# A change to a kernel

A Trainium2 kernel in Tile. Each change is traced through the code before it is run; then its result is given, and at the end why.

## The inputs

From the reference program:

~~~python
kernel_name = 'mk_macaron_d4_jaxref_r8_82cc13'
~~~

The reference program's inputs, by name, type and shape:

~~~text
L0_attn_x: float32 [2, 512, 256]
L0_attn_q_w: float32 [256, 256]
L0_attn_k_w: float32 [256, 256]
L0_attn_v_w: float32 [256, 256]
L0_attn_g_w: float32 [256, 256]
L0_attn_out_w: float32 [256, 256]
L0_attn_fc1_w: float32 [256, 1024]
L0_attn_fc1_b: float32 [1024]
L0_attn_fc2_w: float32 [1024, 256]
L0_attn_fc2_b: float32 [256]
L0_attn_retn_norm_w: float32 [256]
L0_attn_final_norm_w: float32 [256]
L0_ffn_wg_router: float32 [32, 256]
L0_ffn_w_gate: float32 [32, 256, 176]
L0_ffn_w_up: float32 [32, 256, 176]
L0_ffn_w_down: float32 [32, 176, 256]
L0_ffn_ws_gate: float32 [256, 352]
L0_ffn_ws_up: float32 [256, 352]
L0_ffn_ws_down: float32 [352, 256]
L1_attn_Wq: float32 [256, 256]
L1_attn_bq: float32 [256]
L1_attn_Wk: float32 [256, 256]
L1_attn_bk: float32 [256]
L1_attn_Wv: float32 [256, 256]
L1_attn_bv: float32 [256]
L1_attn_Wo: float32 [256, 256]
L1_attn_bo: float32 [256]
L1_attn_Wi: float32 [256, 1]
L1_attn_bi: float32 [1]
L1_ffn_weight: float32 [256, 256]
L1_ffn_bias: float32 [256]
L2_attn_W_in: float32 [256, 1288]
L2_attn_conv_w: float32 [768, 4]
L2_attn_conv_b: float32 [768]
L2_attn_dt_bias: float32 [8]
L2_attn_A_log: float32 [8]
L2_attn_D_param: float32 [8]
L2_attn_norm_w: float32 [512]
L2_attn_W_out: float32 [512, 256]
L2_ffn_wg: float32 [256, 8]
L2_ffn_W: float32 [8, 256, 256]
L2_ffn_b: float32 [8, 256]
L3_attn_in_proj_w: float32 [256, 8512]
L3_attn_conv_w: float32 [4352, 4]
L3_attn_conv_b: float32 [4352]
L3_attn_dt_bias: float32 [64]
L3_attn_A_log: float32 [64]
L3_attn_D_param: float32 [64]
L3_attn_norm_w: float32 [4096]
L3_attn_out_proj_w: float32 [4096, 256]
L3_ffn_gate_w: float32 [8, 256]
L3_ffn_w1: float32 [8, 256, 176]
L3_ffn_w2: float32 [8, 176, 256]
L3_ffn_w3: float32 [8, 256, 176]
L3_ffn_sw1: float32 [256, 176]
L3_ffn_sw2: float32 [176, 256]
L3_ffn_sw3: float32 [256, 176]
~~~

## The kernel

This version passes the check below. Parts that the changes do not touch are left out, as marked.

~~~python
from contextlib import ExitStack, contextmanager, nullcontext
from itertools import groupby
import numpy as np
import concourse.bass as bass
import concourse.tile as tile
from concourse import mybir
F32 = mybir.dt.float32
AF = mybir.ActivationFunctionType
ALU = mybir.AluOpType
AX = mybir.AxisListType
I32 = mybir.dt.int32
PSUM = bass.MemoryType.PSUM
DRAM = bass.MemoryType.DRAM
P = 128
B, S, D = 2, 512, 256
T = B * S
NC = T // P
CB = S // P
KD = D // P
# ... lines 20 to 57 left out
        rows = [(base[:, None, :] * g[:, :, None]).reshape(S, D) for g in (qf, kf)]
# ... lines 59 to 62 left out
class Net:
    def __init__(self, ctx, tc, a, out):
        self.ctx, self.tc, self.nc, self.a, self.out = ctx, tc, tc.nc, a, out
        self.keep = ctx.enter_context(tc.tile_pool(name="keep", bufs=1))
        self.wpool = ctx.enter_context(tc.tile_pool(name="weights", bufs=5))
# ... lines 68 to 78 left out
        self.ident = self.c["ident"]
        self.ones = self.c["le"][:, P : 2 * P]
        self.eps = self.keep.tile([P, 1], F32, name="eps")
        nc.vector.memset(self.eps, EPS)
    def w(self, name):
        return self.wpool.tile([P, WCOLS], F32, tag="w", name=name)
# ... lines 85 to 92 left out
    def evac(self, out, in_):
        self.turn ^= 1
        if self.turn:
            self.nc.vector.tensor_copy(out, in_)
        else:
            self.nc.scalar.copy(out, in_)
    def rsqrt(self, out, in_, scale=1.0):
        self.nc.scalar.activation(out, in_, AF.Sqrt, bias=self.eps, scale=scale)
        self.nc.vector.reciprocal(out, out)
# ... lines 102 to 104 left out
                ps = psum.tile([P, S], F32, tag="mm", name="ps_tr")
# ... lines 106 to 126 left out
        xT = es.enter_context(self.tc.tile_pool(name="xT", bufs=1)).tile([P, KD, T], F32, name="xT")
        with self.tc.tile_pool(name="ln", bufs=1) as p:
# ... lines 129 to 135 left out
        self.rsqrt(r, r, scale=1.0 / D)
# ... lines 137 to 141 left out
        gt = pool.tile([P, NC, e], F32, name="tk_gt")
# ... lines 143 to 160 left out
        ps = psum.tile([P, NC, e], F32, tag="mm", name="ps_lg")
# ... lines 162 to 173 left out
        ps = psum.tile([P, KD, e], F32, tag="mm", name="ps_rt")
# ... lines 175 to 194 left out
        acc = [psA.tile([P, 2, D], F32, tag="acc", name=f"acc{i}") for i in range(2)]
        def front(gv, uv, bw):
            pg = psM.tile([P, S], F32, tag="mm", name="pg")
            pu = psM.tile([P, S], F32, tag="mm", name="pu")
# ... lines 199 to 227 left out
        ct = pool.tile([8, groups, T], F32, name="combT")
        for g in range(groups):
            for half in range(B):
                ps = psum.tile([8, S], F32, tag="mm", name="ps_ct")
# ... lines 232 to 237 left out
    def slot_lists(self, sb, tp, psM, mask, e, n, cap, r):
# ... lines 239 to 242 left out
        GE = P // HI
        NG = e // GE
        pre = tp.tile([P, NC + 1, e], F32, name="sl_pre")
# ... lines 246 to 248 left out
        pos = psM.tile([P, NC + 1, e], F32, tag="mm", name="ps_pos")
        nc.tensor.matmul(pos, self.ones, pre, start=True, stop=False, skip_group_check=True)
# ... lines 251 to 285 left out
            ps = psM.tile([P, GE, LO], F32, tag="mm", name="ps_sl")
# ... lines 287 to 296 left out
        pt = psM.tile([P, nt], F32, tag="mm", name="ps_slt")
# ... lines 298 to 305 left out
    def experts_sparse(self, ew, ps, xes, table, rows, lists, w, ex, f, tiles, per):
        nc = self.nc
        get, put = lists
        FH = f // 2
# ... lines 310 to 384 left out
        units = [(e, tiles[i : i + 2]) for e in ex for i in range(0, len(tiles), 2)]
        N = len(units)
        st, held = {}, {}
        def fetch(n):
            e, js = units[n]
            if e not in held:
                held[e] = load(e)
            st[n] = [held[e], gather(n, e, js)]
# ... lines 393 to 408 left out
    def moe(self, pre, names, E, F, K, FS, PER, tiles, cap, r, scores, scale):
        nc, tc, a = self.nc, self.tc, self.a
        router, wg, wu, wd, sg, su, sd = (a[pre + n] for n in names)
        RW = D + E
        with ExitStack() as es:
# ... lines 414 to 417 left out
            rows = self.dram.tile([r * T, D], F32, name="rows")
# ... lines 419 to 427 left out
            with ExitStack() as fs:
                psA = fs.enter_context(tc.tile_pool(name="f0a", bufs=2, space=PSUM))
                psM = fs.enter_context(tc.tile_pool(name="f0m", bufs=4, space=PSUM))
                psL = fs.enter_context(tc.tile_pool(name="f0l", bufs=2, space=PSUM))
                xT = fs.enter_context(tc.tile_pool(name="xT", bufs=1)).tile([P, KD, T], F32, name="xT")
                work = fs.enter_context(tc.tile_pool(name="f0w", bufs=2))
                sb = fs.enter_context(tc.tile_pool(name="f0", bufs=1))
                with tc.tile_pool(name="ln", bufs=1) as lp:
# ... lines 436 to 463 left out
            with tc.tile_pool(name="f0y", bufs=3) as yp:
                for c in range(NC):
                    y = yp.tile([P, K, D], F32, tag="y8", name="y8")
                    nc.sync.dma_start(y, rv[c, :, :K, :])
                    xc = self.x[:, c, :]
# ... lines 469 to 492 left out
    def l0_attn(self):
        nc, tc, a = self.nc, self.tc, self.a
        pre = "L0_attn_"
        HQ = 32
        NQ = P // HQ
        NG = NH // NQ
        assert NQ == NG
        with ExitStack() as es:
            sb = es.enter_context(tc.tile_pool(name="a0", bufs=1))
            wk = es.enter_context(tc.tile_pool(name="a0w", bufs=2))
            psS = es.enter_context(tc.tile_pool(name="a0s", bufs=1, space=PSUM))
            psM = es.enter_context(tc.tile_pool(name="a0m", bufs=3, space=PSUM))
# ... lines 505 to 515 left out
            nw, fw = self.col(pre + "retn_norm_w", D), self.col(pre + "final_norm_w", D)
# ... lines 517 to 520 left out
            for i in range(2):
                ts.append(sb.tile([P, 2, NH, HQ], F32, name=f"t{i}"))
                nc.gpsimd.memset(ts[i], 0.0)
            for i in range(4):
                vas.append(sb.tile([P, NH, HQ], F32, name=f"va{i}"))
                nc.gpsimd.memset(vas[i], 0.0)
                nc.gpsimd.memset(vas[i][:, :, DH : DH + 1], 1.0)
            for i in range(3):
                kvs.append(sb.tile([P, NG, P], F32, name=f"kv{i}"))
                nc.gpsimd.memset(kvs[i], 0.0)
            h0 = sb.tile([P, NC, D], F32, name="h0")
# ... lines 532 to 549 left out
            def norm(c):
# ... lines 551 to 557 left out
                pt = psM.tile([P, KD, P], F32, tag="mm", name="pt_h")
# ... lines 559 to 564 left out
            def project(c):
                cc, hT = c % CB, S_[c].pop("hT")
                pq = psM.tile([P, 2 * D], F32, tag="mm", name="pq")
                for k in range(KD):
                    nc.tensor.matmul(pq, hT[:, k, :], w1[:, k, 0:2, :], start=(k == 0), stop=(k == KD - 1))
                pv = psM.tile([P, 2, D], F32, tag="mm", name="pv")
                for k in range(KD):
                    nc.tensor.matmul(pv, hT[:, k, :], w1[:, k, 2:4, :], start=(k == 0), stop=(k == KD - 1))
                raw = wk.tile([P, 2 * D], F32, tag="raw", name="raw")
                nc.scalar.copy(raw, pq)
                t1 = wk.tile([P, 2 * D], F32, tag="t1", name="t1")
                t2 = wk.tile([P, 2 * D], F32, tag="t2", name="t2")
                raw2 = raw.rearrange("p (n two) -> p n two", two=2)
                sn2 = tab[:, cc, 1, :].rearrange("p (n two) -> p n two", two=2)
                t22 = t2.rearrange("p (n two) -> p n two", two=2)
                for i in range(2):
                    nc.gpsimd.tensor_tensor(t22[:, :, i], raw2[:, :, 1 - i], sn2[:, :, i], ALU.mult)
                nc.vector.tensor_tensor(t1, pq, tab[:, cc, 0, :], ALU.mult)
                t = ts[c % 2]
                nc.vector.tensor_tensor(
                    t.rearrange("p s h d -> p (s h) d")[:, :, 0:DH],
                    t1.rearrange("p (h d) -> p h d", d=DH),
                    t2.rearrange("p (h d) -> p h d", d=DH),
                    ALU.add,
                )
                va = vas[c % 4]
                nc.scalar.copy(va[:, :, 0:DH], pv[:, 0, :].rearrange("p (h d) -> p h d", h=NH))
                sg = wk.tile([P, D], F32, tag="sg", name="sg", bufs=5)
                nc.scalar.activation(sg, pv[:, 1, :], AF.Silu)
                S_[c].update(t=t, va=va, sg=sg)
            def turn(c):
                cc, t, va = c % CB, S_[c].pop("t"), S_[c]["va"]
                for n, name in ((1, "kT"), (0, "qT")):
                    pt = psM.tile([P, NG, P], F32, tag="mm", name="pt_" + name)
# ... lines 599 to 606 left out
                    pk = psM.tile([P, NG, P], F32, tag="mm", name="pkv")
# ... lines 608 to 636 left out
            def values(c):
                s = S_[c]
                cc, va, sT, qT = c % CB, s.pop("va"), s.pop("sT"), s.pop("qT")
                po = psS.tile([P, NG, P], F32, tag="o", name="po")
                for g in range(NG):
                    for r in range(NQ):
                        nc.tensor.matmul(
# ... lines 644 to 648 left out
                            skip_group_check=True,
                        )
                if cc > 0:
                    for g in range(NG):
                        nc.tensor.matmul(
# ... lines 654 to 658 left out
                            skip_group_check=True,
# ... lines 660 to 662 left out
            def gate(c):
                s = S_[c]
                oT, sg = s.pop("oT"), s.pop("sg")
                pt = psM.tile([P, NG, P], F32, tag="mm", name="pt_o")
# ... lines 667 to 671 left out
                sq = wk.tile([P, NH, DH], F32, tag="sq", name="sq")
# ... lines 673 to 688 left out
            def turn_back(c):
                od = S_[c].pop("od")
                pt = psM.tile([P, KD, P], F32, tag="mm", name="pt_d")
# ... lines 692 to 695 left out
            ssq = sb.tile([P, NC], F32, name="ssq")
            def out(c):
                odT = S_[c].pop("odT")
                pw = psM.tile([P, D], F32, tag="mm", name="pw")
                for k in range(KD):
                    nc.tensor.matmul(pw, odT[:, k, :], w1[:, k, 4, :], start=(k == 0), stop=(k == KD - 1))
                xc, hc = self.x[:, c, :], h0[:, c, :]
                nc.vector.tensor_tensor(hc, hc, pw, ALU.add)
                sq = wk.tile([P, D], F32, tag="hn", name="hsq")
# ... lines 705 to 708 left out
            def mlp_in(b):
# ... lines 710 to 717 left out
                for k in range(KD):
                    pt = psM.tile([P, CB, P], F32, tag="mm", name="pt_m")
# ... lines 720 to 722 left out
            def mlp_up(b, fs):
                if b not in gTs:
                    gTs[b] = wk.tile([P, NF, S], F32, tag="gT", name="gT", bufs=1)
                for f in fs:
                    pf = psS.tile([P, S], F32, tag=f"s{f % 4}", name="pf")
# ... lines 728 to 732 left out
            def mlp_down(b, cs):
                for cc in cs:
                    c = b * CB + cc
                    py = psS.tile([P, D], F32, tag=f"s{cc % 4}", name="py")
# ... lines 737 to 769 left out
    def l1_weights(self):
        nc, tc = self.nc, self.tc
        with tc.tile_pool(name="f1keep", bufs=1) as keep:
            self.bwT = keep.tile([P, KD, D], F32, name="bwT")
            self.hb = self.row("L1_ffn_bias", pool=keep)
            with tc.tile_pool(name="f1p", bufs=1) as sb, tc.tile_pool(name="f1pm", bufs=2, space=PSUM) as psM:
# ... lines 776 to 787 left out
                    ps = psM.tile([P, D], F32, tag="mm", name="ps_bw")
# ... lines 789 to 793 left out
    def l1_ffn(self):
        nc, tc = self.nc, self.tc
        with ExitStack() as es:
            psM = es.enter_context(tc.tile_pool(name="f1m", bufs=8, space=PSUM))
            xT = self.layernorm_T(es, psM)
            nc.vector.tensor_tensor(self.x, self.x, self.hb.unsqueeze(1).to_broadcast([P, NC, D]), ALU.add)
            for c in range(NC):
                ps = psM.tile([P, D], F32, tag="mm", name="ps_y")
# ... lines 802 to 806 left out
    def l1_attn(self):
        nc, tc, a = self.nc, self.tc, self.a
        pre = "L1_attn_"
# ... lines 810 to 813 left out
        with ExitStack() as es:
            psS = es.enter_context(tc.tile_pool(name="a1s", bufs=1, space=PSUM))
            psM = es.enter_context(tc.tile_pool(name="a1m", bufs=2, space=PSUM))
            sb = es.enter_context(tc.tile_pool(name="a1", bufs=1))
            wt = self.w("w4")[:, : KD * 4 * D].rearrange("p (k n d) -> p k n d", k=KD, n=4)
# ... lines 819 to 824 left out
            before = sb.tile([P, CB, S], F32, name="before")
# ... lines 826 to 830 left out
            xT = sb.tile([P, KD, T], F32, name="xT")
            self.transpose_tokens(xn, xT, psM)
            nc.vector.tensor_tensor(self.x, self.x, bo.unsqueeze(1).to_broadcast([P, NC, D]), ALU.add)
            pi = psM.tile([P, NC], F32, tag="mm", name="pi")
# ... lines 835 to 853 left out
                pb = psM.tile([P, S], F32, tag="mm", name="pb")
# ... lines 855 to 884 left out
                    pq = psM.tile([P, S], F32, tag="mm", name="pq")
# ... lines 886 to 897 left out
            for b in range(B):
                px = psM.tile([P, KD + 1, P], F32, tag="mm", name="px")
# ... lines 900 to 919 left out
                pk = psM.tile([P, KD, P], F32, tag="mm", name="pk")
                for m in range(KD):
                    for k in range(KD):
                        nc.tensor.matmul(
                            pk[:, m, :],
                            wt[:, k, 1, m * P : (m + 1) * P],
# ... lines 926 to 931 left out
                for m in range(KD):
                    nc.vector.scalar_tensor_tensor(kT[:, m, :], pk[:, m, :], bk[:, m : m + 1], used, ALU.add, ALU.mult)
                    nc.gpsimd.tensor_tensor(
                        kb[:, m],
                        kT[:, m, :].unsqueeze(1).to_broadcast([P, GH, P]),
                        self.c["hm"].unsqueeze(2).to_broadcast([P, GH, P]),
                        ALU.mult,
                    )
                km.append(kb)
                pv = psM.tile([P, D], F32, tag="mm", name="pv")
                for k in range(KD):
                    nc.tensor.matmul(pv, xk[:, k, :], wt[:, k, 2, :], start=(k == 0), stop=(k == KD - 1))
# ... lines 944 to 950 left out
                va.append(v)
            Q = 4
            NQ = NH // Q
            units = [(c, q) for c in range(NC) for q in range(NQ)]
            st = {}
            po = {}
            mx = sb.tile([P, NC, NH], F32, name="mx")
            def scores(n):
                c, q = units[n]
                g, h0 = q // 2, (q % 2) * Q
                ps = psS.tile([P, Q, P], F32, name=f"ps_s{n % 2}")
                nc.tensor.matmul(
                    ps, qT[:, g, c * P : (c + 1) * P], km[c // CB][:, g, h0 : h0 + Q, :], start=True, stop=True
                )
                m = mx[:, c, q * Q : (q + 1) * Q]
                nc.vector.tensor_reduce(m, ps, AX.X, ALU.max)
                p = sb.tile([P, Q, P], F32, name=f"p{n % 4}")
                nc.vector.tensor_tensor(p, ps, m.unsqueeze(2).to_broadcast([P, Q, P]), ALU.subtract)
                nc.scalar.activation(p, p, AF.Exp)
                st[n] = p
            def turn(n):
                p = st[n]
                pt = psS.tile([P, Q, P], F32, name=f"ps_t{n % 2}")
                for h in range(Q):
                    nc.tensor.transpose(pt[:, h, :], p[:, h, :], self.ident)
                pT = sb.tile([P, Q, P], F32, name=f"pT{n % 2}")
                nc.scalar.copy(pT, pt)
                st[n] = pT
            def values(n):
                c, q = units[n]
                if q == 0:
                    po[c] = psS.tile([P, NH, DH + 1], F32, name=f"po{c % 2}")
                pT = st.pop(n)
                for h in range(Q):
                    nc.tensor.matmul(
                        po[c][:, q * Q + h, :], pT[:, h, :], va[c // CB][:, q * Q + h, :], start=True, stop=True
                    )
                if q == NQ - 1:
                    finish(c, po.pop(c))
            def finish(c, pc):
                em = sb.tile([P, NH], F32, tag="em", name="em", bufs=2)
                nc.scalar.activation(em, mx[:, c, :], AF.Exp, scale=-1.0)
                nc.vector.scalar_tensor_tensor(em, em, float(S - P), pc[:, :, DH], ALU.mult, ALU.add)
                nc.vector.reciprocal(em, em)
                o = sb.tile([P, NH, DH], F32, tag="o", name="o", bufs=2)
                nc.vector.tensor_tensor(
                    o, pc[:, :, 0:DH], em.unsqueeze(2).to_broadcast([P, NH, DH]), ALU.mult
                )
                outs[c] = o.rearrange("p h d -> p (h d)")
            def project(c):
                of = outs.pop(c)
                pt = psM.tile([P, KD, P], F32, tag="mm", name="pt2")
                for k in range(KD):
                    nc.tensor.transpose(pt[:, k, :], of[:, k * P : (k + 1) * P], self.ident)
                oT = sb.tile([P, KD, P], F32, tag="oT", name="oT", bufs=2)
                nc.scalar.copy(oT, pt)
                pw = psM.tile([P, D], F32, tag="mm", name="pw")
                for k in range(KD):
                    nc.tensor.matmul(pw, oT[:, k, :], wt[:, k, 3, :], start=(k == 0), stop=(k == KD - 1))
                nc.vector.tensor_tensor(self.x[:, c, :], self.x[:, c, :], pw, ALU.add)
            outs = {}
            N = len(units)
            for n in range(N + 5):
# ... lines 1014 to 1019 left out
                if n >= 5 and (n - 5) % NQ == NQ - 1:
                    project((n - 5) // NQ)
    @contextmanager
    def l2_weights(self):
        nc, tc, a = self.nc, self.tc, self.a
        E = 8
        pre = "L2_ffn_"
        with tc.tile_pool(name="f2keep", bufs=1) as keep:
# ... lines 1028 to 1030 left out
            nc.sync.dma_start(self.wg8, a[pre + "wg"].rearrange("(k p) e -> p k e", p=P))
            nc.sync.dma_start(self.b8, a[pre + "b"])
            with tc.tile_pool(name="f2pm", bufs=4, space=PSUM) as psM:
                for e0 in range(0, E, 4):
                    wn = self.w("w8")[:, : 4 * KD * D].rearrange("p (e c d) -> p e c d", e=4, c=KD)
                    for e in range(4):
                        nc.sync.dma_start(wn[:, e], a[pre + "W"][e0 + e].rearrange("(c p) d -> p c d", p=P))
                    for k in range(KD):
                        for e2 in range(0, 4, 2):
                            ps = psM.tile([P, 2, KD, P], F32, tag="mm", name="ps_w8")
                            for e in range(2):
                                for c in range(KD):
                                    nc.tensor.transpose(
                                        ps[:, e, c, :], wn[:, e2 + e, c, k * P : (k + 1) * P], self.ident
                                    )
                            self.evac(
# ... lines 1047 to 1050 left out
    def l2_ffn(self):
        nc, tc = self.nc, self.tc
        E = 8
        with ExitStack() as es:
            psM = es.enter_context(tc.tile_pool(name="f2m", bufs=8, space=PSUM))
            xT = self.layernorm_T(es, psM)
            sb = es.enter_context(tc.tile_pool(name="f2", bufs=1))
            lg = self.logits(sb, psM, xT, self.wg8, E)
            m = sb.tile([P, NC], F32, name="m")
            oh = sb.tile([P, NC, E], F32, name="oh")
            bc = m.unsqueeze(2).to_broadcast([P, NC, E])
            nc.vector.tensor_reduce(m, lg, AX.X, ALU.max)
            nc.vector.tensor_tensor(oh, lg, bc, ALU.is_equal)
            nc.vector.tensor_tensor(lg, lg, bc, ALU.subtract)
            nc.scalar.activation(lg, lg, AF.Exp)
            nc.vector.tensor_tensor(oh, oh, self.c["desc"].unsqueeze(1).to_broadcast([P, NC, E]), ALU.mult)
            nc.vector.tensor_reduce(m, oh, AX.X, ALU.max)
            nc.vector.tensor_tensor(oh, oh, bc, ALU.is_equal)
            nc.vector.tensor_reduce(m, lg, AX.X, ALU.add)
            nc.vector.reciprocal(m, m)
            nc.vector.tensor_tensor(lg, lg, bc, ALU.mult)
            nc.vector.scalar_tensor_tensor(lg, lg, 0.5, oh, ALU.mult, ALU.mult)
            combT = self.comb_transposed(sb, psM, lg, 1)
            for c in range(NC):
                cs = slice(c * P, (c + 1) * P)
                xc = self.x[:, c, :]
                pb = psM.tile([P, D], F32, tag="mm", name="pb")
                nc.tensor.matmul(pb, combT[:, 0, cs], self.b8, start=True, stop=True)
                nc.vector.tensor_tensor(xc, xc, pb, ALU.add)
                for e2 in range(E // 2):
                    ps = psM.tile([P, 2, D], F32, tag="mm", name="ps_y")
                    for k in range(KD):
                        nc.tensor.matmul(
                            ps, xT[:, k, cs], self.w8T[:, k, 2 * e2 : 2 * e2 + 2, :], start=(k == 0), stop=(k == KD - 1)
                        )
                    for e in range(2):
                        ei = 2 * e2 + e
                        nc.vector.scalar_tensor_tensor(
                            xc, ps[:, e, :], lg[:, c, ei : ei + 1], xc, ALU.mult, ALU.add
                        )
    def mamba(self, pre, win, wout, nh):
        nc, tc, a = self.nc, self.tc, self.a
        HP, HG = 64, 8
        DI = nh * HP
        NG = nh // HG
# ... lines 1096 to 1108 stand in the diff
            cw = sb.tile([P, NX + 2, 4], F32, name="cw")
            nc.gpsimd.dma_start(cw, a[pre + "conv_w"].rearrange("(m p) w -> p m w", p=P))
            cb = sb.tile([P, NX + 2], F32, name="cb")
# ... lines 1112 to 1160 stand in the diff
                for k in range(KD):
# ... lines 1162 to 1175 stand in the diff
            Bt = sb.tile([P, NC, P], F32, name="Bt")
# ... lines 1177 to 1183 stand in the diff
                pm = psM.tile([P, CB, P], F32, tag="mm", name="pm")
                for cc in range(CB):
                    cs = slice(b * S + cc * P, b * S + (cc + 1) * P)
                    bt = BT[:, cc * P : (cc + 1) * P]
                    nc.tensor.transpose(pb[:, cc, :], bt, self.ident)
                    nc.tensor.matmul(pm[:, cc, :], bt, CT[:, cs], start=True, stop=True)
                nc.scalar.copy(Bt[:, b * CB : (b + 1) * CB, :], pb)
                nc.vector.tensor_tensor(
                    M[:, b * CB : (b + 1) * CB, :],
                    pm,
# ... lines 1194 to 1346 stand in the diff
        self.mamba("L3_attn_", "in_proj_w", "out_proj_w", 64)
    def store(self):
        self.nc.sync.dma_start(
            self.out.rearrange("b (c p) d -> p b c d", p=P), self.x.rearrange("p (b c) d -> p b c d", b=B)
        )
STAGES = [
    "l0_ffn", "l0_attn", "l0_ffn",
    "l1_ffn", "l1_attn", "l1_ffn",
    "l2_ffn", "l2_attn", "l2_ffn",
    "l3_ffn", "l3_attn", "l3_ffn",
]
def macaron_kernel(tc, a, out, stages=STAGES):
    with ExitStack() as ctx:
        net = Net(ctx, tc, a, out)
        for layer, parts in groupby(stages, lambda s: s[:2]):
            with getattr(net, layer + "_weights", nullcontext)():
                for s in parts:
                    getattr(net, s)()
        net.store()
def build(inputs, stages=STAGES):
    import concourse.bacc as bacc
    nc = bacc.Bacc("TRN2", target_bir_lowering=False, num_devices=1)
    given = {**inputs, "cst": _const_array(), "tab": _retention_tables()}
    arrays, args = {}, {}
    for name, v in given.items():
        v = np.ascontiguousarray(v)
        arrays[f"in_{name}_dram"] = v
        args[name] = nc.dram_tensor(f"in_{name}_dram", v.shape, mybir.dt.from_np(v.dtype), kind="ExternalInput").ap()
    out = nc.dram_tensor("out_0_dram", (B, S, D), F32, kind="ExternalOutput").ap()
# ... lines 1376 to 1383 left out
~~~

## The check

Each version is built for the chip and then run in the instruction-level simulator with its race detector on. The run must end, and the outputs must be finite and agree with the reference within bounds. A version can fail by a data race, a semaphore race, a deadlock, NaN or inf, wrong values, a read of memory that it has not written, or a refusal by the build. The simulator fills memory that was never written with NaN and refuses most reads of bytes that still belong to an earlier tile. Tile gives a tile its slot at its first write; tiles of one tag take their slots in the order in which the code first writes them, while other ready work may be reordered; a deadlock over slots is found when the kernel is built. The race detector takes semaphore waits and drains, with what follows from them, as order. Queue order serves between TensorE's matmuls and transposes, except in the row-tile case below; on another engine it does not order a compute instruction's write after an earlier compute instruction's read, whatever the distance. It also counts as data races, when nothing orders them, two engines on one PSUM bank and 32-partition quadrant, reads included; two matmuls from different row tiles of one tiling mode into one bank and quadrant; and two Pool instructions in which different Q7 cores both read or both write the same 16 partitions, the cores being counted from each operand's start partition. A wait on an engine's compute instruction covers its earlier compute instructions. Most reads of SBUF or PSUM bytes last written under another tensor's name are refused, padding included.

## Change 1, to the kernel above

~~~diff
--- before.py
+++ after.py
@@ -1096,13 +1096,15 @@
         GC = HG * HP
         NM = GC // P
         NX = DI // P
+        TOP = 85.0
         win, wout = a[pre + win], a[pre + wout]
         with ExitStack() as es:
             psM = es.enter_context(tc.tile_pool(name=pre + "m", bufs=4, space=PSUM))
             xT = self.layernorm_T(es, psM)
             sb = es.enter_context(tc.tile_pool(name=pre + "s", bufs=1))
-            psD = es.enter_context(tc.tile_pool(name=pre + "d", bufs=2, space=PSUM))
+            dram = es.enter_context(tc.tile_pool(name=pre + "h", bufs=1, space=DRAM))
             psY = es.enter_context(tc.tile_pool(name=pre + "y", bufs=2, space=PSUM))
+            psA = es.enter_context(tc.tile_pool(name=pre + "a", bufs=1, space=PSUM))
             NB = 2 * P + nh
             wb = self.w("wb")[:, : KD * NB].rearrange("p (k f) -> p k f", k=KD)
             nc.sync.dma_start(wb, win[:, 2 * DI :].rearrange("(k p) f -> p k f", p=P))
@@ -1112,49 +1114,78 @@
             nc.gpsimd.dma_start(cb, a[pre + "conv_b"].rearrange("(m p) -> p m", p=P))
             nw = sb.tile([P, NX], F32, name="nw")
             nc.gpsimd.dma_start(nw, a[pre + "norm_w"].rearrange("(m p) -> p m", p=P))
-            prm = sb.tile([P, 3, nh], F32, name="prm")
-            for n, name in enumerate(("dt_bias", "A_log", "D_param")):
+            prm = sb.tile([P, 2, nh], F32, name="prm")
+            for n, name in enumerate(("dt_bias", "A_log")):
                 nc.gpsimd.dma_start(prm[:, n, :], a[pre + name].partition_broadcast(P))
+            dcol = sb.tile([P, NX], F32, name="dcol")
+            for i in range(2):
+                nc.gpsimd.dma_start(
+                    dcol[i * HP : (i + 1) * HP, :],
+                    a[pre + "D_param"].rearrange("(m two) -> two m", two=2)[i].partition_broadcast(HP),
+                )
             dt = sb.tile([P, NC, nh], F32, name="dt")
             dA = sb.tile([P, NC, nh], F32, name="dA")
-            tmp = es.enter_context(ExitStack())
-            tp = tmp.enter_context(tc.tile_pool(name=pre + "t", bufs=1))
-            t1 = tp.tile([P, NC, nh], F32, name="dt1")
-            t2 = tp.tile([P, NC, nh], F32, name="dt2")
-            t3 = tp.tile([P, NC, nh], F32, name="dt3")
-            pd = psM.tile([P, NC, nh], F32, tag="mm", name="pd")
-            for c in range(NC):
-                for k in range(KD):
-                    nc.tensor.matmul(
-                        pd[:, c, :], xT[:, k, c * P : (c + 1) * P], wb[:, k, 2 * P :], start=(k == 0), stop=(k == KD - 1)
-                    )
-            nc.vector.tensor_tensor(t1, pd, prm[:, 0, :].unsqueeze(1).to_broadcast([P, NC, nh]), ALU.add)
-            nc.vector.tensor_scalar(dt, t1, 0.0, None, ALU.max)
-            nc.vector.scalar_tensor_tensor(t2, t1, -1.0, t1, ALU.mult, ALU.min)
-            nc.scalar.activation(t1, t2, AF.Exp)
-            nc.vector.tensor_scalar(t2, t1, 1.0, None, ALU.add)
-            nc.scalar.activation(dA, t2, AF.Ln)
-            nc.vector.tensor_scalar(t2, t2, 1.0, None, ALU.subtract)
-            nc.vector.tensor_scalar(t3, t2, 0.0, None, ALU.is_equal)
-            nc.vector.tensor_tensor(t2, t2, t3, ALU.add)
-            nc.vector.tensor_tensor(dA, dA, t3, ALU.add)
-            nc.vector.reciprocal(t2, t2)
-            nc.vector.tensor_tensor(dA, dA, t2, ALU.mult)
-            nc.vector.tensor_tensor(dA, dA, t1, ALU.mult)
-            nc.vector.tensor_tensor(dt, dt, dA, ALU.add)
-            nc.scalar.activation(prm[:, 1, :], prm[:, 1, :], AF.Exp)
-            nc.vector.scalar_tensor_tensor(
-                dA, dt, -1.0, prm[:, 1, :].unsqueeze(1).to_broadcast([P, NC, nh]), ALU.mult, ALU.mult
-            )
-            ecum = sb.tile([P, NC, nh], F32, name="ecum")
             dec = sb.tile([P, NC, nh], F32, name="dec")
             cd = sb.tile([P, NC, nh], F32, name="cd")
-            for out, lhsT in ((ecum, self.c["le"][:, :P]), (dec, self.c["gt"]), (cd, self.ones)):
-                ps = psM.tile([P, NC, nh], F32, tag="mm", name="ps_dec")
-                nc.tensor.matmul(ps, lhsT, dA, start=True, stop=True)
-                nc.scalar.activation(out, ps, AF.Exp)
-            nc.vector.tensor_tensor(dec, dec, dt, ALU.mult)
-            tmp.close()
+            jb = sb.tile([P, NC, nh], F32, name="jb")
+            rows = dram.tile([2, NG, NC, HG * P], F32, name="rows")
+            with tc.tile_pool(name=pre + "t", bufs=1) as tp:
+                t1 = tp.tile([P, NC, nh], F32, name="dt1")
+                t2 = tp.tile([P, NC, nh], F32, name="dt2")
+                t3 = tp.tile([P, NC, nh], F32, name="dt3")
+                pd = psM.tile([P, NC, nh], F32, tag="mm", name="pd")
+                for c in range(NC):
+                    for k in range(KD):
+                        nc.tensor.matmul(
+                            pd[:, c, :], xT[:, k, c * P : (c + 1) * P], wb[:, k, 2 * P :], start=(k == 0), stop=(k == KD - 1)
+                        )
+                nc.vector.tensor_tensor(t1, pd, prm[:, 0, :].unsqueeze(1).to_broadcast([P, NC, nh]), ALU.add)
+                nc.vector.tensor_scalar(dt, t1, 0.0, None, ALU.max)
+                nc.vector.scalar_tensor_tensor(t2, t1, -1.0, t1, ALU.mult, ALU.min)
+                nc.scalar.activation(t1, t2, AF.Exp)
+                nc.vector.tensor_scalar(t2, t1, 1.0, None, ALU.add)
+                nc.scalar.activation(dA, t2, AF.Ln)
+                nc.vector.tensor_scalar(t2, t2, 1.0, None, ALU.subtract)
+                nc.vector.tensor_scalar(t3, t2, 0.0, None, ALU.is_equal)
+                nc.vector.tensor_tensor(t2, t2, t3, ALU.add)
+                nc.vector.tensor_tensor(dA, dA, t3, ALU.add)
+                nc.vector.reciprocal(t2, t2)
+                nc.vector.tensor_tensor(dA, dA, t2, ALU.mult)
+                nc.vector.tensor_tensor(dA, dA, t1, ALU.mult)
+                nc.vector.tensor_tensor(dt, dt, dA, ALU.add)
+                nc.vector.tensor_scalar(t1, dt, 1e-18, None, ALU.max)
+                nc.scalar.activation(jb, t1, AF.Ln)
+                nc.scalar.activation(prm[:, 1, :], prm[:, 1, :], AF.Exp)
+                nc.vector.scalar_tensor_tensor(
+                    dA, dt, -1.0, prm[:, 1, :].unsqueeze(1).to_broadcast([P, NC, nh]), ALU.mult, ALU.mult
+                )
+                cr = tp.tile([nh, 2, T], F32, name="cr")
+                for b in range(B):
+                    ps = psM.tile([nh, S], F32, tag="mm", name="ps_row")
+                    for cc in range(CB):
+                        nc.tensor.matmul(
+                            ps[:, cc * P : (cc + 1) * P],
+                            dA[:, b * CB + cc, :],
+                            self.c["le"][:, :P],
+                            start=True,
+                            stop=True,
+                        )
+                    nc.vector.tensor_copy(cr[:, 0, b * S : (b + 1) * S], ps)
+                    nc.scalar.activation(cr[:, 1, b * S : (b + 1) * S], ps, AF.Exp)
+                for i in range(2):
+                    for g in range(NG):
+                        nc.sync.dma_start(
+                            rows[i, g].rearrange("c (h t) -> h c t", t=P),
+                            cr[g * HG : (g + 1) * HG, i, :].rearrange("h (c t) -> h c t", t=P),
+                        )
+                ps = psM.tile([P, NC, nh], F32, tag="mm", name="ps_cum")
+                nc.tensor.matmul(ps, self.c["le"][:, :P], dA, start=True, stop=True)
+                nc.vector.tensor_tensor(jb, jb, ps, ALU.subtract)
+                for out, lhsT in ((dec, self.c["gt"]), (cd, self.ones)):
+                    ps = psM.tile([P, NC, nh], F32, tag="mm", name="ps_dec")
+                    nc.tensor.matmul(ps, lhsT, dA, start=True, stop=True)
+                    nc.scalar.activation(out, ps, AF.Exp)
+                nc.vector.tensor_tensor(dec, dec, dt, ALU.mult)
             wk = es.enter_context(tc.tile_pool(name=pre + "w", bufs=2))
             def conv(wv, m, b, out):
                 pp = psM.tile([P, S], F32, tag="mm", name="pp")
@@ -1162,14 +1193,11 @@
                     nc.tensor.matmul(
                         pp, wv[:, k, :], xT[:, k, b * S : (b + 1) * S], start=(k == 0), stop=(k == KD - 1)
                     )
-                raw = wk.tile([P, 3 + S], F32, tag="raw", name="raw")
-                nc.gpsimd.memset(raw[:, 0:3], 0.0)
-                nc.scalar.copy(raw[:, 3:], pp)
-                acc = wk.tile([P, S], F32, tag="cacc", name="cacc", bufs=1)
-                nc.vector.tensor_scalar(acc, raw[:, 3:], cw[:, m, 3:4], None, ALU.mult)
-                for w in range(3):
+                acc = wk.tile([P, S], F32, tag="cacc", name="cacc")
+                nc.scalar.mul(acc, pp, cw[:, m, 3:4])
+                for w in range(2, -1, -1):
                     nc.vector.scalar_tensor_tensor(
-                        acc, raw[:, w : w + S], cw[:, m, w : w + 1], acc, ALU.mult, ALU.add
+                        acc[:, 3 - w :], pp[:, : S - 3 + w], cw[:, m, w : w + 1], acc[:, 3 - w :], ALU.mult, ALU.add
                     )
                 nc.scalar.activation(out, acc, AF.Silu, bias=cb[:, m : m + 1])
             CT = sb.tile([P, T], F32, name="CT")
@@ -1177,7 +1205,7 @@
             M = sb.tile([P, NC, P], F32, name="M")
             for b in range(B):
                 bs = slice(b * S, (b + 1) * S)
-                BT = wk.tile([P, S], F32, tag="xc", name="BT")
+                BT = wk.tile([P, S], F32, tag="sq", name="BT")
                 conv(wb[:, :, 0:P], NX, b, BT)
                 conv(wb[:, :, P : 2 * P], NX + 1, b, CT[:, bs])
                 pb = psM.tile([P, CB, P], F32, tag="mm", name="pb")
@@ -1194,153 +1222,201 @@
                     self.c["le"][:, :P].unsqueeze(1).to_broadcast([P, CB, P]),
                     ALU.mult,
                 )
-            yacc = sb.tile([P, NC, D], F32, name="yacc")
-            ssq = sb.tile([P, NC, NG], F32, name="ssq")
-            le4 = self.c["le"][:, :P].unsqueeze(1).to_broadcast([P, 4, P])
             def bp(t):
                 return t.unsqueeze(2).to_broadcast([P, HG, HP])
-            def load_group(g):
+            def new_unit(b, g):
                 wt = self.w("wt")
-                wz = wt[:, : KD * GC].rearrange("p (k f) -> p k f", k=KD)
-                wx = wt[:, KD * GC : 2 * KD * GC].rearrange("p (k f) -> p k f", k=KD)
-                wo = wt[:, 2 * KD * GC : 2 * KD * GC + NM * D].rearrange("p (c d) -> p c d", d=D)
+                u = {"g": g, "b": b}
+                u["wz"] = wt[:, : KD * GC].rearrange("p (k f) -> p k f", k=KD)
+                u["wx"] = wt[:, KD * GC : 2 * KD * GC].rearrange("p (k f) -> p k f", k=KD)
+                u["wo"] = wt[:, 2 * KD * GC : 2 * KD * GC + NM * D].rearrange("p (c d) -> p c d", d=D)
                 gc = slice(g * GC, (g + 1) * GC)
-                nc.sync.dma_start(wx, win[:, DI + g * GC : DI + (g + 1) * GC].rearrange("(k p) f -> p k f", p=P))
-                nc.sync.dma_start(wz, win[:, gc].rearrange("(k p) f -> p k f", p=P))
-                nc.sync.dma_start(wo, wout[gc, :].rearrange("(c p) d -> p c d", p=P))
-                for m in range(NM):
-                    nc.vector.tensor_scalar(
-                        wo[:, m, :], wo[:, m, :], nw[:, g * NM + m : g * NM + m + 1], None, ALU.mult
-                    )
-                return wz, wx, wo
-            def new_unit(g, b, weights):
-                u = {"g": g, "b": b, "w": weights}
-                u["xt"] = wk.tile([P, CB, GC], F32, tag="xt", name="xt")
-                u["sg"] = wk.tile([P, CB, GC], F32, tag="sg", name="sg")
+                nc.sync.dma_start(
+                    u["wx"], win[:, DI + g * GC : DI + (g + 1) * GC].rearrange("(k p) f -> p k f", p=P)
+                )
+                nc.sync.dma_start(u["wz"], win[:, gc].rearrange("(k p) f -> p k f", p=P))
+                nc.sync.dma_start(u["wo"], wout[gc, :].rearrange("(c p) d -> p c d", p=P))
+                u["xt"] = self.w("xt")[:, : CB * GC].rearrange("p (c f) -> p c f", c=CB)
+                u["xc"] = wk.tile([P, NM, S], F32, tag="xc", name="xc")
                 u["state"] = wk.tile([P, HG, HP], F32, tag="state", name="state")
                 return u
             def prep_front(u, m):
-                wz, wx, _ = u["w"]
-                u["xc"] = wk.tile([P, S], F32, tag="xc", name="xc")
-                conv(wx[:, :, m * P : (m + 1) * P], u["g"] * NM + m, u["b"], u["xc"])
-                c = u["b"] * CB + m
-                pz = psM.tile([P, GC], F32, tag="mm", name="pz")
-                for k in range(KD):
-                    nc.tensor.matmul(
-                        pz, xT[:, k, c * P : (c + 1) * P], wz[:, k, :], start=(k == 0), stop=(k == KD - 1)
-                    )
-                nc.scalar.activation(u["sg"][:, m, :], pz, AF.Silu)
+                wo, g = u["wo"], u["g"]
+                conv(u["wx"][:, :, m * P : (m + 1) * P], g * NM + m, u["b"], u["xc"][:, m, :])
+                nc.vector.tensor_scalar(
+                    wo[:, m, :], wo[:, m, :], nw[:, g * NM + m : g * NM + m + 1], None, ALU.mult
+                )
             def prep_back(u, m):
                 pt = psM.tile([P, CB, P], F32, tag="mm", name="pt")
                 for cc in range(CB):
-                    nc.tensor.transpose(pt[:, cc, :], u["xc"][:, cc * P : (cc + 1) * P], self.ident)
-                self.evac(u["xt"][:, :, m * P : (m + 1) * P], pt)
-            def chunk_front(u, cc):
+                    nc.tensor.transpose(pt[:, cc, :], u["xc"][:, m, cc * P : (cc + 1) * P], self.ident)
+                nc.scalar.copy(u["xt"][:, :, m * P : (m + 1) * P], pt)
+            def fetch(u, cc):
                 c = u["b"] * CB + cc
-                hs = slice(u["g"] * HG, (u["g"] + 1) * HG)
-                k = {"u": u, "cc": cc, "c": c, "hs": hs}
-                k["x3"] = x3 = u["xt"][:, cc, :].rearrange("p (h d) -> p h d", h=HG)
-                k["xdt"] = wk.tile([P, HG, HP], F32, tag="xdt", name="xdt")
-                nc.vector.tensor_tensor(k["xdt"], x3, bp(dt[:, c, hs]), ALU.mult)
-                k["y"] = wk.tile([P, HG, HP], F32, tag="y", name="y", bufs=3)
-                k["lm"] = []
-                for q in range(HG // 4):
-                    h0 = u["g"] * HG + q * 4
-                    r = wk.tile([P, 4, P], F32, tag="r", name="r")
-                    nc.gpsimd.tensor_tensor(
-                        r, dA[:, c, h0 : h0 + 4].unsqueeze(2).to_broadcast([P, 4, P]), le4, ALU.mult
-                    )
-                    pf = psD.tile([P, 4, P], F32, tag="pf", name="pf")
-                    nc.tensor.matmul(pf, self.c["gt"], r, start=True, stop=True)
-                    lm = wk.tile([P, 4, P], F32, tag="lm", name="lm", bufs=4)
-                    nc.scalar.activation(lm, pf, AF.Exp)
-                    nc.vector.tensor_tensor(lm, lm, M[:, c, :].unsqueeze(1).to_broadcast([P, 4, P]), ALU.mult)
-                    k["lm"].append(lm)
-                nc.gpsimd.tensor_tensor(k["y"], x3, bp(prm[:, 2, hs]), ALU.mult)
+                k = {"u": u, "cc": cc, "c": c, "hs": slice(u["g"] * HG, (u["g"] + 1) * HG)}
+                k["lm"] = wk.tile([P, HG, P], F32, tag="lm", name="lm", bufs=3)
+                nc.sync.dma_start(k["lm"].rearrange("p h t -> p (h t)"), rows[0, u["g"], c].partition_broadcast(P))
+                if cc > 0:
+                    k["ce"] = wk.tile([P, HG, P], F32, tag="ce", name="ce", bufs=3)
+                    nc.sync.dma_start(
+                        k["ce"].rearrange("p h t -> p (h t)"), rows[1, u["g"], c].partition_broadcast(P)
+                    )
                 return k
-            def chunk_main(k):
-                u, cc, c, hs, y, state = k["u"], k["cc"], k["c"], k["hs"], k["y"], k["u"]["state"]
-                if cc < CB - 1:
-                    xd = wk.tile([P, HG, HP], F32, tag="xd", name="xd", bufs=1)
-                    nc.vector.tensor_tensor(xd, k["x3"], bp(dec[:, c, hs]), ALU.mult)
-                if cc > 0:
-                    po = psM.tile([P, HG, HP], F32, tag="mm", name="po")
-                    nc.tensor.matmul(po, CT[:, c * P : (c + 1) * P], state, start=True, stop=True)
-                    yo = wk.tile([P, HG, HP], F32, tag="yo", name="yo", bufs=1)
-                    nc.vector.tensor_tensor(yo, po, bp(ecum[:, c, hs]), ALU.mult)
-                    nc.vector.tensor_tensor(y, y, yo, ALU.add)
-                py = psY.tile([P, HG, HP], F32, tag="py", name="py")
+            def decays(k):
+                c, lm = k["c"], k["lm"]
                 for h in range(HG):
-                    nc.tensor.matmul(py[:, h, :], k["lm"][h // 4][:, h % 4, :], k["xdt"][:, h, :], start=True, stop=True)
+                    n = k["u"]["g"] * HG + h
+                    nc.vector.tensor_scalar(
+                        lm[:, h, :], lm[:, h, :], jb[:, c, n : n + 1], TOP, ALU.add, ALU.min
+                    )
+                nc.scalar.activation(lm, lm, AF.Exp)
+                nc.vector.tensor_tensor(lm, lm, M[:, c, :].unsqueeze(1).to_broadcast([P, HG, P]), ALU.mult)
+                if k["cc"] > 0:
+                    ct = CT[:, c * P : (c + 1) * P].unsqueeze(1).to_broadcast([P, HG, P])
+                    nc.gpsimd.tensor_tensor(k["ce"], k["ce"], ct, ALU.mult)
+            def z_gate(k):
+                u, c = k["u"], k["c"]
+                pz = psM.tile([P, NM, P], F32, tag="mm", name="pz")
+                for m in range(NM):
+                    for kk in range(KD):
+                        nc.tensor.matmul(
+                            pz[:, m, :],
+                            u["wz"][:, kk, m * P : (m + 1) * P],
+                            xT[:, kk, c * P : (c + 1) * P],
+                            start=(kk == 0),
+                            stop=(kk == KD - 1),
+                        )
+                k["sg"] = wk.tile([P, NM, P], F32, tag="sg", name="sg")
+                nc.scalar.activation(k["sg"], pz, AF.Silu)
+                if k["cc"] < CB - 1:
+                    k["xd"] = wk.tile([P, HG, HP], F32, tag="xd", name="xd")
+                    x3 = u["xt"][:, k["cc"], :].rearrange("p (h d) -> p h d", h=HG)
+                    nc.gpsimd.tensor_tensor(k["xd"], x3, bp(dec[:, c, k["hs"]]), ALU.mult)
+            def main(k):
+                u, cc, c, state = k["u"], k["cc"], k["c"], k["u"]["state"]
+                py = k["py"] = psY.tile([P, NM, P], F32, tag="py", name="py")
+                for m in range(NM):
+                    srcs = [(u["xt"][:, cc, :], k["lm"])]
+                    if cc > 0:
+                        srcs.append((state.rearrange("p h d -> p (h d)"), k["ce"]))
+                    for n, (w, v) in enumerate(srcs):
+                        for i in range(2):
+                            h = 2 * m + i
+                            nc.tensor.matmul(
+                                py[i * HP : (i + 1) * HP, m, :],
+                                w[:, h * HP : (h + 1) * HP],
+                                v[:, h, :],
+                                start=(m == 0 and n == 0),
+                                stop=(n == len(srcs) - 1),
+                                skip_group_check=True,
+                            )
                 if cc < CB - 1:
                     pst = psM.tile([P, HG, HP], F32, tag="mm", name="pst")
-                    nc.tensor.matmul(pst, Bt[:, c, :], xd, start=True, stop=True)
+                    nc.tensor.matmul(pst, Bt[:, c, :], k["xd"], start=True, stop=True)
                     if cc == 0:
                         nc.scalar.copy(state, pst)
                     else:
-                        nc.vector.tensor_tensor(state, state, bp(cd[:, c, hs]), ALU.mult)
+                        nc.gpsimd.tensor_tensor(state, state, bp(cd[:, c, k["hs"]]), ALU.mult)
                         nc.vector.tensor_tensor(state, state, pst, ALU.add)
-                nc.vector.tensor_tensor(y, y, py, ALU.add)
-                k["yf"] = yf = y.rearrange("p h d -> p (h d)")
-                sg = u["sg"][:, cc, :]
-                nc.vector.tensor_tensor(yf, yf, sg, ALU.mult)
-                nc.scalar.activation(sg, yf, AF.Square, accum_out=ssq[:, c, u["g"] : u["g"] + 1])
-            def chunk_turn(k):
-                pt = psM.tile([P, NM, P], F32, tag="mm", name="pt2")
+            sqs = sb.tile([P, CB, GC], F32, name="sqs")
+            def finish(k):
+                u, cc, py = k["u"], k["cc"], k["py"]
+                y = k["y"] = wk.tile([P, NM, P], F32, tag="y", name="y")
                 for m in range(NM):
-                    nc.tensor.transpose(pt[:, m, :], k["yf"][:, m * P : (m + 1) * P], self.ident)
-                k["yT"] = wk.tile([P, NM, P], F32, tag="yT", name="yT")
-                self.evac(k["yT"], pt)
-            def chunk_tail(k):
-                c, wo = k["c"], k["u"]["w"][2]
-                pw = psM.tile([P, D], F32, tag="mm", name="pw")
+                    n = u["g"] * NM + m
+                    nc.vector.scalar_tensor_tensor(
+                        y[:, m, :],
+                        u["xc"][:, m, cc * P : (cc + 1) * P],
+                        dcol[:, n : n + 1],
+                        py[:, m, :],
+                        ALU.mult,
+                        ALU.add,
+                    )
+                nc.gpsimd.tensor_tensor(y, y, k["sg"], ALU.mult)
+                yf = y.rearrange("p m t -> p (m t)")
+                if u["g"] == 0:
+                    nc.scalar.activation(sqs[:, cc, :], yf, AF.Square)
+                else:
+                    sq = wk.tile([P, GC], F32, tag="sq", name="sq")
+                    nc.scalar.activation(sq, yf, AF.Square)
+                    nc.gpsimd.tensor_tensor(sqs[:, cc, :], sqs[:, cc, :], sq, ALU.add)
+            yacc = [psA.tile([P, 2, D], F32, name=f"yacc{i}") for i in range(CB // 2)]
+            def project(k):
+                u, cc = k["u"], k["cc"]
                 for m in range(NM):
-                    nc.tensor.matmul(pw, k["yT"][:, m, :], wo[:, m, :], start=(m == 0), stop=(m == NM - 1))
-                if k["u"]["g"] == 0:
-                    nc.scalar.copy(yacc[:, c, :], pw)
-                else:
-                    nc.vector.tensor_tensor(yacc[:, c, :], yacc[:, c, :], pw, ALU.add)
+                    nc.tensor.matmul(
+                        yacc[cc // 2][:, cc % 2, :],
+                        k["y"][:, m, :],
+                        u["wo"][:, m, :],
+                        start=(u["g"] == 0 and m == 0 and cc % 2 == 0),
+                        stop=(u["g"] == NG - 1 and m == NM - 1),
+                        skip_group_check=True,
+                    )
+            def add_row(b):
+                pr = psM.tile([P, CB], F32, tag="mm", name="pr")
+                for cc in range(CB):
+                    for m in range(NM):
+                        nc.tensor.matmul(
+                            pr[:, cc : cc + 1],
+                            sqs[:, cc, m * P : (m + 1) * P],
+                            self.ones[:, 0:1],
+                            start=(m == 0),
+                            stop=(m == NM - 1),
+                        )
+                rs = wk.tile([P, CB], F32, tag="rs", name="rs")
+                self.rsqrt(rs, pr, scale=1.0 / DI)
+                for cc in range(CB):
+                    xc = self.x[:, b * CB + cc, :]
+                    nc.vector.scalar_tensor_tensor(
+                        xc, yacc[cc // 2][:, cc % 2, :], rs[:, cc : cc + 1], xc, ALU.mult, ALU.add
+                    )
             assert NM == CB
-            units = [(g, b) for g in range(NG) for b in range(B)]
-            weights = load_group(0)
-            u = new_unit(0, 0, weights)
+            us = {}
+            order = [(b, g) for b in range(B) for g in range(NG)]
+            steps = [(n, cc) for n in range(len(order)) for cc in range(CB)]
+            NS = len(steps)
+            def unit(n):
+                if n not in us:
+                    us[n] = new_unit(*order[n])
+                return us[n]
+            ks = {}
+            def chunk(s):
+                if s < NS and s not in ks:
+                    ks[s] = fetch(unit(steps[s][0]), steps[s][1])
+            unit(0)
+            chunk(0)
+            chunk(1)
             for m in range(NM):
-                prep_front(u, m)
-                prep_back(u, m)
-            now = chunk_front(u, 0)
-            before = None
-            for n in range(len(units)):
-                nxt = None
-                if n + 1 < len(units):
-                    g, b = units[n + 1]
-                    if b == 0:
-                        weights = load_group(g)
-                    nxt = new_unit(g, b, weights)
-                for cc in range(CB):
-                    if nxt:
-                        prep_front(nxt, cc)
-                    if before:
-                        chunk_turn(before)
-                    chunk_main(now)
-                    if before:
-                        chunk_tail(before)
-                    before = now
-                    if nxt:
-                        prep_back(nxt, cc)
-                    if cc + 1 < CB:
-                        now = chunk_front(u, cc + 1)
-                    elif nxt:
-                        now = chunk_front(nxt, 0)
-                u = nxt
-            chunk_turn(before)
-            chunk_tail(before)
-            rs = sb.tile([P, NC], F32, name="rs")
-            nc.vector.tensor_reduce(rs, ssq, AX.X, ALU.add)
-            self.rsqrt(rs, rs, scale=1.0 / DI)
-            for c in range(NC):
-                nc.vector.scalar_tensor_tensor(
-                    self.x[:, c, :], yacc[:, c, :], rs[:, c : c + 1], self.x[:, c, :], ALU.mult, ALU.add
-                )
+                prep_front(us[0], m)
+                if m:
+                    prep_back(us[0], m - 1)
+            decays(ks[0])
+            back = (us[0], NM - 1)
+            for s in range(NS + 1):
+                if s > 0:
+                    finish(ks[s - 1])
+                if s == NS:
+                    break
+                n, cc = steps[s]
+                nxt = n + 1 < len(order)
+                chunk(s + 2)
+                if nxt:
+                    prep_front(unit(n + 1), cc)
+                if back:
+                    prep_back(*back)
+                    back = None
+                z_gate(ks[s])
+                if s > 0:
+                    project(ks.pop(s - 1))
+                    if n and cc == 0 and order[n][1] == 0:
+                        add_row(order[n - 1][0])
+                main(ks[s])
+                if nxt:
+                    back = (us[n + 1], cc)
+                if s + 1 < NS:
+                    decays(ks[s + 1])
+            project(ks.pop(NS - 1))
+            add_row(B - 1)
     def l2_attn(self):
         self.mamba("L2_attn_", "W_in", "W_out", 8)
     def l3_attn(self):
~~~

### Trace

**1. Hunks in order.**
- Pools: `psD` (2 PSUM slots) goes; `dram` and `psA` (`bufs=1`) come; `TOP = 85.0`.
- Set-up: `prm` loses row 2. New: `dcol`, `jb`, `rows` in DRAM, `cr` in `tp`, `ps_row` and `ps_cum` on tag `mm`. `ecum` goes.
- `conv`: `raw` and its memset go; taps read `pp` from PSUM; `cacc` gets 2 slots.
- `BT` moves from tag `xc` to `sq`.
- Body: `wt` and `xt` per unit on tag `w`; `xc` grows to `[P, NM, S]`; `lm`, `ce` come by DMA; `py` is transposed; `yacc` moves to PSUM; `sqs` replaces `ssq`; the loop becomes b-major.

Numbers: GC = 512, NM = CB = 4, NC = 8. NG = 1 and NS = 8 for L2; NG = 8 and NS = 64 for L3.

**2. PSUM banks.** `psM` takes 4, `psY` 2 (`py` is 4·128·4 = 2048 B), `psA` two tags of 2048 B. The total is 8 of 8. `ps_cum` at nh = 64 is 8·64·4 = 2048 B, one bank.

**3. SBUF, L3, per partition.**
- `wk` in KiB: `cacc` 4, `sq` 4, `xc` 16, `state` 4, `lm` 12, `ce` 12, `sg` 4, `xd` 4, `y` 4: 64.
- Old `wk`: `raw` 4, `cacc` 2, `xc` 4, `xt` 16, `sg` 16, `state` 4, `xdt` 4, `y` 6, `r` 4, `lm` 8, `xd` 2, `yo` 2, `yT` 4: 76.
- `sb`: `yacc` (8) and `ecum` (2) give way to `sqs` (8) and `jb` (2).
- `tp` grows from 6 to 14 and closes before `wk` opens.

The peak falls. `WCOLS` is left out; `wt` already took 3072 columns and `xt` takes 2048.

**4. Tag `w`, 5 slots: a deadlock?** First writes run wb, wt0, xt0 (`prep_back(us[0], 0)`), wt1 (s = 0), xt1 (s = 1), wt2, xt2.
- `chunk(s + 2)` reaches unit n+1 at cc = 2, after `unit(n + 1)` made it at cc = 0.
- At s = 4, `new_unit(2)` writes wt2, the sixth tile. wb was last read by the B/C `conv` calls, so its slot frees.
- wt0 is last read by `project(ks.pop(3))` at s = 4; xt0 by `main` at s = 3. xt2 is written at s = 5, with wt1, xt1, wt2 live.
- At most four are live when a tile is requested, that one included: at s = 4 they are wt0, wt1, xt1, wt2.

Five slots suffice, provided no other `w` tile lives through this stage; `l2_weights` uses `wn` only for transposes.

**5. Other tags.**
- `xc`, 2 slots: xc2 is first written at s = 4, after `finish(ks[3])` at the top of that step read xc0 last.
- `lm`, 3 slots: `chunk(s + 2)` holds s, s+1, s+2; lm(s−1) was read by `main` in step s−1. `ce` is sparser.
- `y`, 2: y(s−1) is written and projected within step s. `py`, 2: py(s−1) is read before py(s) is written. `sg`, 2: the same.
- `state`, 2: first written by `nc.scalar.copy(state, pst)` at cc = 0, last read at cc = 3.
- `mm`: `pp`, `pt`, `pz`, `pr`, `pst` are each consumed in the function that writes them.

No tile waits on a reader that comes later in the code.

**6. Written before read?**
- `xt` columns of m = 3 come from `back`, flushed before `z_gate` and `main` of cc = 0: at s = 0 from `back = (us[0], NM - 1)`, at s = 4 from s = 3.
- `decays(ks[s + 1])` reads `lm`, `jb`, `M`, `ce`, `CT`, none of them `xt`.
- `rows`: the loops over i and g write every slab, c = 0..7, before `fetch`.
- `sqs[:, cc, :]` is written at g = 0 before any add.
- `dcol`: both halves are written. Partition half i, column n holds D[2n+i], the head of channels n·128 + i·64.

Every read has a writer under its own name.

**7. `conv`.** w = 2 adds `pp[:, :511]` to `acc[:, 1:]`; w = 0 adds `pp[:, :509]` to `acc[:, 3:]`. The old code added x[t+w−3]·cw[w], the same terms with zero padding. Each instruction has one PSUM tensor input. The ScalarE and VectorE reads of `pp` are chained through `acc`. In `ps_row`, `tensor_copy` and `activation` read one bank with no data link, but both sit in one tile, and Tile serializes same-bank pairs of two engines within a tensor.

**8. Decay values.** With `M` masked by `le` on [j, t], `cr[h, 0]` is cum[t] and `jb` is ln dt[j] − cum[j]. So exp(sum) = dt[j]·exp(cum[t] − cum[j]), the old `lm` times `xdt`.

Can the masked side give inf·0? `ALU.min` with 85 caps the value at about 8.2e36, below 3.4e38, and `M` is 0 there. The floor `1e-18` keeps Ln finite. `ce[n, h, t]` = exp(cum)·C[n, t], with cum ≤ 0; contracted with `state[n, h, d]` it gives the old `yo`, transposed. Cancellation at |cum| near 1000 costs about 1e-4 relative; the bounds are not printed.

**9. Written-bits of `py`.** The Trainium skill, "PSUM — Partial Sum Buffer", states that a first matmul clears bits over the bank on the quadrants it writes, and that a later one adds where the bit is set and overwrites where it is clear.
- m = 0, n = 0: i = 0 clears partitions 0–63, i = 1 clears 64–127.
- m = 0, n = 1 adds onto columns 0–127.
- m = 1..3, n = 0 finds clear bits and overwrites; n = 1 adds.

The halves are column tiles with K = 128 from partition 0, so no row tiles meet.

**10. Written-bits of `yacc`.** At g = 0: cc = 0, m = 0 clears bank 0. cc = 1, m = 0 has no start and overwrites columns 256–511. cc = 2 clears its own tile, another bank. g = 1..7 add everywhere. In `pr`, each column's group closes before the next `start`, which clears bits and keeps data.

**11. The batch boundary: is row 0 overwritten before `add_row(0)`?** L3, s = 32 (n = 8, cc = 0): `finish(ks[31])` adds to `sqs[:, 3]`, `project` closes `yacc[1]`, then `add_row(order[7][0])` with b = 0 runs. The first writes for b = 1 come at s = 33, in `finish(ks[32])` and `project`. L2: s = 4, n = 1, `order[1][1] == 0` fires likewise. At s = NS, `finish` runs, then `project` and `add_row(1)`. `self.x` is updated while `xT`, a separate tile, is read.

**12. Engines.** The GpSimd operands `ce`, `CT`, `xd`, `xt`, `dec`, `state`, `cd`, `y`, `sg`, `sqs`, `sq` are all SBUF and start at partition 0, so each core keeps its own partitions. The DMAs from `cr` start at partition 8g and take partitions from dim 0. The `dcol` DMAs have 4-byte runs, 64·32 at most, into disjoint partitions. Waits for the DRAM round trip come from tile tracking on `rows`.

**13. Weighing.** No fault was found. The riskiest access is the interleaved accumulation in `yacc`, closed by `start=(u["g"] == 0 and m == 0 and cc % 2 == 0)` together with `add_row` placed before step 33. Open are the full PSUM, the strided `dcol` DMA and the rounding in step 8. The version should pass.

Verdict before the run: it passes the check (chance of passing: 66 in 100).

### Result

The version passed the check. It also gave the right result on a Trainium2 chip.

## Why change 1 passed

A near version produced NaN or inf:

~~~text
NonfiniteError: dt.float32@lm_9461_set:[[1024, 128], [1, 1024]]_acted has 10820 nonfinite elements, 8.2550048828125%
~~~

From that version to this one:

~~~diff
--- before.py
+++ after.py
@@ -1097,5 +1097,5 @@
         NM = GC // P
         NX = DI // P
-        HUGE = 3.0e38
+        TOP = 85.0
         win, wout = a[pre + win], a[pre + wout]
         with ExitStack() as es:
@@ -1264,10 +1264,12 @@
                 return k
             def decays(k):
-                c, hs, lm = k["c"], k["hs"], k["lm"]
-                nc.gpsimd.tensor_tensor(lm, lm, jb[:, c, hs].unsqueeze(2).to_broadcast([P, HG, P]), ALU.add)
+                c, lm = k["c"], k["lm"]
+                for h in range(HG):
+                    n = k["u"]["g"] * HG + h
+                    nc.vector.tensor_scalar(
+                        lm[:, h, :], lm[:, h, :], jb[:, c, n : n + 1], TOP, ALU.add, ALU.min
+                    )
                 nc.scalar.activation(lm, lm, AF.Exp)
-                nc.vector.scalar_tensor_tensor(
-                    lm, lm, HUGE, M[:, c, :].unsqueeze(1).to_broadcast([P, HG, P]), ALU.min, ALU.mult
-                )
+                nc.vector.tensor_tensor(lm, lm, M[:, c, :].unsqueeze(1).to_broadcast([P, HG, P]), ALU.mult)
                 if k["cc"] > 0:
                     ct = CT[:, c * P : (c + 1) * P].unsqueeze(1).to_broadcast([P, HG, P])
@@ -1290,5 +1292,5 @@
                     k["xd"] = wk.tile([P, HG, HP], F32, tag="xd", name="xd")
                     x3 = u["xt"][:, k["cc"], :].rearrange("p (h d) -> p h d", h=HG)
-                    nc.vector.tensor_tensor(k["xd"], x3, bp(dec[:, c, k["hs"]]), ALU.mult)
+                    nc.gpsimd.tensor_tensor(k["xd"], x3, bp(dec[:, c, k["hs"]]), ALU.mult)
             def main(k):
                 u, cc, c, state = k["u"], k["cc"], k["c"], k["u"]["state"]
@@ -1331,5 +1333,5 @@
                         ALU.add,
                     )
-                nc.vector.tensor_tensor(y, y, k["sg"], ALU.mult)
+                nc.gpsimd.tensor_tensor(y, y, k["sg"], ALU.mult)
                 yf = y.rearrange("p m t -> p (m t)")
                 if u["g"] == 0:
~~~

The fragile place is `decays`. The input of `nc.scalar.activation(lm, lm, AF.Exp)` is cum[t] − cum[j] + ln dt[j] over the full 128×128 square of each head. `dA` is never positive, so for t < j, the side that `M` masks afterwards, the difference is non-negative and can pass 88.7, where an fp32 exp overflows. The line that holds is `jb[:, c, n : n + 1], TOP, ALU.add, ALU.min` with `TOP = 85.0`, placed before the Exp. The result stays at or below about 8.2e36. On the kept side the exponent is at most ln dt, so the cap does not bind for dt below e^85.

The near version added `jb` unclamped, ran the Exp, and only then applied `HUGE` with `ALU.min`. The message names `lm_9461_set` with suffix `_acted`, likely that Exp's output: 128 × 1024 = 131072 elements, and 10820 of them is 8.255 %. The deciding rule comes from the message: a nonfinite intermediate is refused even where a later line would clamp it. By the code, min(inf, 3.0e38) times a zero of `M` gives 0, so that version's final output may have been right; no chip run of it is shown.

The trace in hindsight. The forecast was right. Step 8 words one product wrongly: exp(sum), before `M`, is on the kept side the old decay times `dt`, not "the old `lm` times `xdt`"; the `x` inside `xdt` now comes from `xt` in the matmul. Step 8 decided it: "`ALU.min` with 85 caps the value at about 8.2e36". It asked about "inf·0", but the near run shows that the inf alone is refused, so the cap's place before the Exp is what counts. Step 13 ranked `yacc` above this risk. Step 8 rested on the left-out contents of `le` and a guessed "|cum| near 1000"; steps 3 and 4 on the left-out `WCOLS` and other `w` tiles. The pass settles the full 8 banks, the strided `dcol` DMA and the rounding for these inputs.

To carry over. When a change exponentiates a difference of cumulative sums over a full square and masks it afterwards, check that the exponent is capped below about 88.7 before the Exp. A clamp after the Exp still leaves inf in the tile, which this check refuses.
